# A change to a kernel

A Trainium2 kernel in Tile. Each change is traced through the code before it is run; then its result is given, and at the end why.

## The inputs

From the reference program:

~~~python
kernel_name = 'mk_adj_preln_d2_adj_512_d2737d'
def setup_inputs(seed: int = 0):
    np.random.seed(seed)
    _w = jnp.asarray
    def _rec_inputs():
        import jax
        import jax.numpy as jnp
        _gk = jax.random.key(seed)
        x = 7.22e-05 + 1 * jax.random.normal(jax.random.fold_in(_gk, 1), (64, 256, 512), jnp.float32)
        _a = jax.random.bernoulli(jax.random.fold_in(_gk, 2), 0.03125, (256, 256))
        _af = _a.astype(jnp.float32)
        adj = _af
        return x, adj
    x, adj = _rec_inputs()
    def _L0_gnn_setup():
        import jax, jax.numpy as jnp
        import numpy as np
        B, N, D = (8, 2048, 512)
        key = jax.random.key(seed)
        k1, k2, k3, k4, k5 = jax.random.split(key, 5)
        neuron_states = jax.random.normal(k1, (B, N, D), dtype=jnp.float32)
        adjacency = jax.random.randint(k2, (N, N), 0, 2).astype(jnp.float32)
        scale = 1.0 / np.sqrt(D)
        Wq = jax.random.normal(k3, (D, D), dtype=jnp.float32) * scale
        Wk = jax.random.normal(k4, (D, D), dtype=jnp.float32) * scale
        Wv = jax.random.normal(k5, (D, D), dtype=jnp.float32) * scale
        return {'neuron_states': neuron_states, 'adjacency': adjacency, 'Wq': Wq, 'Wk': Wk, 'Wv': Wv}
    _L0_gnn_all = _L0_gnn_setup()
    _L0_gnn_in = {k: v for k, v in _L0_gnn_all.items() if k in ('Wq', 'Wk', 'Wv', )}
    del _L0_gnn_all
    def _L1_gnn_setup():
        import jax, jax.numpy as jnp
        import numpy as np
        B, N, D, O = (8, 4096, 512, 512)
        key = jax.random.key(seed)
        k1, k2, k3, k4 = jax.random.split(key, 4)
        x = jax.random.normal(k1, (B, N, D), dtype=jnp.float32)
        adj = jax.random.uniform(k2, (N, N), dtype=jnp.float32)
        weight = jax.random.normal(k3, (D, O), dtype=jnp.float32) * 0.02
        bias = jax.random.normal(k4, (O,), dtype=jnp.float32) * 0.02
        return {'x': x, 'adj': adj, 'weight': weight, 'bias': bias}
    _L1_gnn_all = _L1_gnn_setup()
    _L1_gnn_in = {k: v for k, v in _L1_gnn_all.items() if k in ('weight', 'bias', )}
    del _L1_gnn_all
    return {
        "x": x,
        "adj": adj,
        "L0_gnn_Wq": _L0_gnn_in["Wq"],
        "L0_gnn_Wk": _L0_gnn_in["Wk"],
        "L0_gnn_Wv": _L0_gnn_in["Wv"],
        "L1_gnn_weight": _L1_gnn_in["weight"],
        "L1_gnn_bias": _L1_gnn_in["bias"],
    }
~~~

## The kernel

This version passes the check below.

~~~python
from contextlib import ExitStack
import concourse.bass as bass
import concourse.tile as tile
from concourse import mybir
from concourse.bass import ts
from concourse.masks import make_identity
from concourse._compat import with_exitstack
F32 = mybir.dt.float32
F32R = mybir.dt.float32r
I32 = mybir.dt.int32
AF = mybir.ActivationFunctionType
ALU = mybir.AluOpType
EngineType = mybir.EngineType
EPS = 1e-5
@with_exitstack
def kernel_body(
    ctx: ExitStack,
    tc: tile.TileContext,
    x: bass.AP,
    adj: bass.AP,
    wq: bass.AP,
    wk: bass.AP,
    wv: bass.AP,
    weight: bass.AP,
    bias: bass.AP,
    out: bass.AP,
):
    nc = tc.nc
    P = 128
    B, N, D = x.shape
    DC = D // P
    NC = N // P
    NB = 2
    TC = NB * NC
    T = NB * N
    NP = B // NB
    HD = D // 2
    HT_ = T // 2
    HC = DC // 2
    S = 32
    xs = x.rearrange("(i b) (c p) d -> i p b c d", b=NB, p=P)
    outs = out.rearrange("(i b) (c p) d -> i p b c d", b=NB, p=P)
    const = ctx.enter_context(tc.tile_pool(name="const", bufs=1))
    twice = ctx.enter_context(tc.tile_pool(name="twice", bufs=2))
    work = ctx.enter_context(tc.tile_pool(name="work", bufs=1))
    small = ctx.enter_context(tc.tile_pool(name="small", bufs=3))
    ps_m = ctx.enter_context(tc.tile_pool(name="ps_m", bufs=8, space=bass.MemoryType.PSUM))
    X, H, HL, G, V, R, H2, Y, HL2, Y2, second_h = ({} for _ in range(11))
    ring = [const.tile([P, NB, NC, D], F32, name=f"x_ring{n}") for n in range(5)]
    blocks = const.tile([P, TC, DC, P], F32, name="blocks")
    v_room = const.tile([P, D], F32, name="v_room")
    def load(i, queue=nc.sync):
        X[i] = ring[i % len(ring)]
        queue.dma_start(out=X[i], in_=xs[i])
    wq_sb = work.tile([P, DC, D], F32, tag="g", name="wq_sb")
    wk_sb = twice.tile([P, DC, D], F32, tag="v", name="wk_sb")
    wv_sb = work.tile([P, DC, D], F32, tag="h2", name="wv_sb")
    adj_sb = work.tile([P, NC, N], F32, tag="placed", name="adj_sb")
    w_sb = const.tile([P, DC, D], F32, name="w_sb")
    bias_bc = const.tile([P, D], F32, name="bias_bc")
    nc.scalar.dma_start(out=adj_sb, in_=adj.rearrange("(c p) n -> p c n", p=P))
    for e in range(DC):
        nc.sync.dma_start(out=wq_sb[:, e], in_=wq[e * P : (e + 1) * P, :])
        nc.scalar.dma_start(out=wk_sb[:, e], in_=wk[e * P : (e + 1) * P, :])
    load(0)
    ones = const.tile([P, 1], F32, name="ones")
    nc.gpsimd.memset(ones, 1.0)
    warm = work.tile([P, P], F32, tag="turned", name="warm")
    nc.gpsimd.memset(warm, 0.0)
    ident = const.tile([P, P], F32, name="ident")
    make_identity(nc, ident)
    def load_wv():
        nc.scalar.dma_start(out=wv_sb, in_=wv.rearrange("(c p) d -> p c d", p=P))
    def load_w_and_bias():
        nc.scalar.dma_start(out=w_sb, in_=weight.rearrange("(c p) d -> p c d", p=P))
        nc.scalar.dma_start(
            out=bias_bc, in_=bass.AP(tensor=bias.tensor, offset=bias.offset, ap=[[0, P], [1, D]])
        )
    def flat(t):
        return t.rearrange("p b c d -> p (b c) d")
    def right_blocks(w):
        return lambda j, k: w[:, j * HC : (j + 1) * HC, k * HD : (k + 1) * HD]
    def right_operands(b, t):
        sub = nc.vector.tensor_sub
        diff = t[3] if len(t) > 3 else b(0, 1)
        steps = [
            lambda: sub(t[1], b(1, 1), b(0, 1)),
            lambda: sub(diff, b(0, 1), b(0, 0)),
            lambda: sub(t[0], b(1, 1), diff),
            lambda: sub(t[2], b(1, 0), t[0]),
        ]
        return {1: b(0, 0), 2: b(1, 0), 3: b(1, 1), 4: t[2], 5: diff, 6: t[0], 7: t[1]}, steps
    def weight_operands(w, name):
        t = const.tile([P, 3, HC, HD], F32, name=f"{name}_t")
        return right_operands(right_blocks(w), [t[:, n] for n in range(3)])
    def second_right(right, name):
        factors, steps = {}, []
        for n in (2, 3):
            t = const.tile([P, 3, P], F32, name=f"{name}_t{n}")
            factors[n], more = right_operands(
                lambda j, k, f=right[n]: f[:, j, ts(k, P)], [t[:, r] for r in range(3)]
            )
            steps += more
        return factors, steps
    def run(steps):
        for step in steps:
            step()
    def left_blocks(at):
        return lambda i, j: at[:, j * HC : (j + 1) * HC, i]
    def left_factors(a, s):
        v = nc.vector
        total = s[3] if len(s) > 3 else a(1, 0)
        steps = [
            lambda: v.tensor_sub(s[0], a(0, 0), a(1, 0)),
            lambda: v.tensor_add(total, a(1, 0), a(1, 1)),
            lambda: v.tensor_sub(s[1], total, a(0, 0)),
            lambda: v.tensor_sub(s[2], a(0, 1), s[1]),
        ]
        return {1: a(0, 0), 2: a(0, 1), 3: s[2], 4: a(1, 1), 5: total, 6: s[1], 7: s[0]}, steps
    def left_operands(pool, at, tag, i):
        s = pool.tile([P, 3, HC, HT_], F32, tag=tag, name=f"{tag}_{i}")
        return left_factors(left_blocks(at), [s[:, n] for n in range(3)])
    def winograd_steps(product, take, early=False):
        bank_a = ps_m.tile([P, 512], F32, tag="pm", name="bank_a")
        bank_c = ps_m.tile([P, 512], F32, tag="pm", name="bank_c")
        bank_b = ps_m.tile([P, 512], F32, tag="pm", name="bank_b")
        order = [
            (bank_a, 1, True, 0, 0, True),
            (bank_c, 5, True, 1, 1, True),
            (bank_a, 6, False, 0, 1, True),
            (bank_c, 3, False, 0, 1, False),
            (bank_a, 7, False, 1, 1, False),
            (bank_b, 2, True, 0, 0, False),
            (bank_a, 4, False, 1, 0, True),
        ]
        if early:
            order.insert(1, order.pop(5))
        def step(bank, n, start, i, k, first):
            product(bank, n, start)
            take(i, k, bank, first)
        return [(lambda args=args: step(*args)) for args in order]
    def two_levels(product, take, matmul, add):
        bank_a = ps_m.tile([P, 512], F32, tag="pm", name="bank_a")
        bank_c = ps_m.tile([P, 512], F32, tag="pm", name="bank_c")
        bank_d = ps_m.tile([P, 512], F32, tag="pm", name="bank_d")
        bank_e = ps_m.tile([P, 512], F32, tag="pm", name="bank_e")
        by_k = bank_d.rearrange("p (k s n) -> p k s n", k=2, s=2)
        at_b, at_c = by_k[:, :, 0], by_k[:, :, 1]
        at_a = bank_e[:, : 2 * P].rearrange("p (k n) -> p k n", k=2)
        def both(at, n, start=False):
            for k in range(2):
                matmul(at[:, k], k + 2, n, start and k == 0)
        def a1():
            product(bank_a, 1, True)
            take(0, 0, bank_a, True)
        def c5():
            product(bank_c, 5, True)
            take(1, 1, bank_c, True)
        def a6():
            product(bank_a, 6, False)
            take(0, 1, bank_a, True)
        def c():
            take(0, 1, bank_c, False)
        def a7():
            product(bank_a, 7, False)
            take(1, 1, bank_a, False)
        def a4():
            product(bank_a, 4, False)
            take(1, 0, bank_a, True)
        def g1():
            both(at_a, 1, True)
            both(at_c, 5, True)
            add(0, 0, at_a)
            add(1, 1, at_c)
        def g2():
            both(at_a, 6)
            both(at_c, 3)
            add(0, 1, at_a)
        def g3():
            both(at_a, 7)
            both(at_b, 2)
            add(1, 1, at_a)
            add(0, None, bank_d)
        def g4():
            both(at_a, 4)
            add(1, 0, at_a)
        return dict(a1=a1, c5=c5, a6=a6, c=c, a7=a7, a4=a4, g1=g1, g2=g2, g3=g3, g4=g4)
    def winograd(product, take, side={}, early=False):
        run_steps(winograd_steps(product, take, early), side)
    def run_steps(steps, side):
        for at, step in enumerate(steps):
            step()
            run(side.get(at, ()))
    def product_tokens_moving(left, right):
        def product(bank, n, start):
            for e in range(HC):
                for d in range(HC):
                    nc.tensor.matmul(
                        bank[:, e * HT_ : (e + 1) * HT_], right[n][:, d, ts(e, P)], left[n][:, d, :],
                        start=(start and e == 0 and d == 0), stop=(d == HC - 1),
                        skip_group_check=True,
                    )
        return product
    def product_weights_moving(left, right):
        def product(bank, n, start):
            for b in range(NB):
                for d in range(HC):
                    nc.tensor.matmul(
                        bank[:, b * HD : (b + 1) * HD], left[n][:, d, ts(b, P)], right[n][:, d, :],
                        start=(start and b == 0 and d == 0), stop=(d == HC - 1),
                        skip_group_check=True,
                    )
        return product
    def product_of_tokens(left, right):
        def product(bank, n, start):
            for b in range(NB):
                for d in range(HC):
                    nc.tensor.matmul(
                        bank[:, ts(b, P)], right[n][:, d, ts(b, P)], left[n][:, d, ts(b, P)],
                        start=(start and b == 0 and d == 0), stop=(d == HC - 1),
                        skip_group_check=True,
                    )
        return product
    def norm(src):
        st = small.tile([P, TC, 6], F32, tag="st", name="st")
        mv = small.tile([P, TC, 2], F32, tag="mv", name="mv")
        rs = small.tile([P, TC], F32, tag="rs", name="rs")
        nb = small.tile([P, TC], F32, tag="nb", name="nb")
        def chunk(c):
            nc.vector.bn_stats(st[:, c, :], src[:, c, :])
            nc.vector.bn_aggr(mv[:, c, :], st[:, c, :])
        def root():
            nc.vector.tensor_scalar(rs, mv[:, :, 1], 0.0, EPS, op0=ALU.max, op1=ALU.add)
            nc.scalar.activation(rs, rs, AF.Sqrt)
        def end():
            nc.vector.reciprocal(rs, rs)
            nc.vector.scalar_tensor_tensor(nb, mv[:, :, 0], -1.0, rs, op0=ALU.mult, op1=ALU.mult)
        def relu(dst, c):
            nc.scalar.activation(
                dst, src[:, c, :], AF.Relu, bias=nb[:, c : c + 1], scale=rs[:, c : c + 1]
            )
        return [(lambda c=c: chunk(c)) for c in range(TC)], root, end, relu
    def norm_by_scalar(src):
        sm = small.tile([P, TC], F32, tag="sm", name="sm")
        sq = small.tile([P, TC], F32, tag="sq", name="sq")
        rs = small.tile([P, TC], F32, tag="rs", name="rs")
        nb = small.tile([P, TC], F32, tag="nb", name="nb")
        scratch = blocks.rearrange("p c d e -> p (c d e)")[:, 3 * D :]
        def total(c):
            nc.scalar.activation(scratch, src[:, c, :], AF.Copy, accum_out=sm[:, c : c + 1])
        def mean():
            nc.vector.tensor_single_scalar(sm, sm, -1.0 / D, op=ALU.mult)
        def square(c):
            nc.scalar.activation(
                scratch, src[:, c, :], AF.Square, bias=sm[:, c : c + 1], accum_out=sq[:, c : c + 1]
            )
        def root():
            nc.vector.tensor_scalar(sq, sq, 0.0, EPS * D, op0=ALU.max, op1=ALU.add)
            nc.scalar.activation(rs, sq, AF.Sqrt, scale=1.0 / D)
        def end():
            nc.vector.reciprocal(rs, rs)
            nc.vector.tensor_tensor(nb, sm, rs, ALU.mult)
        def relu(dst, c):
            nc.scalar.activation(
                dst, src[:, c, :], AF.Relu, bias=nb[:, c : c + 1], scale=rs[:, c : c + 1]
            )
        def each(f):
            return [(lambda c=c: f(c)) for c in range(TC)]
        return each(total), mean, each(square), root, end, relu
    def ln0(i):
        if i == 0:
            H[i] = blocks.rearrange("p c d e -> p c (d e)")
        else:
            H[i] = work.tile([P, TC, D], F32, tag="hy", name=f"h_{i}")
        h = H[i]
        chunks, root, end, relu = norm(flat(X[i]))
        return chunks, root, end, [(lambda c=c: relu(h[:, c, :], c)) for c in range(TC)]
    def relus_of_h(i, relu):
        H[i] = h = work.tile([P, TC, D], F32, tag="hy", name=f"h_{i}")
        return [(lambda c=c: relu(h[:, c, :], c)) for c in range(TC)]
    def new_ht(i):
        hh = twice.tile([P, DC * NC + 3 * HC, HT_], F32, tag="ht", name=f"ht_{i}")
        ht = hh[:, : DC * NC].rearrange("p (d h) n -> p d h n", h=NC)
        pair = hh[:, DC * NC : DC * NC + 2 * HC].rearrange("p (d e) n -> p d e n", e=2)
        HL[i], sums = left_factors(left_blocks(ht), [hh[:, DC * NC + 2 * HC :], pair[:, :, 1], pair[:, :, 0]])
        def second():
            room = work.tile([P, 4, 2, P], F32, tag="hs2", name=f"hs2_{i}")
            two = hh[:, HC * NC : DC * NC + 2 * HC].rearrange("p (w d e) n -> p w d e n", w=2, e=2)
            factors, steps = left_factors(
                lambda b, d: two[:, :, d, 0, ts(b, P)], [room[:, n] for n in range(4)]
            )
            HL2[i] = {k: {n: f[:, k - 2] for n, f in factors.items()} for k in (2, 3)}
            return steps
        second_h[i] = second
        return ht, sums
    def transposes_by_matmul(i):
        h = H.pop(i)
        ht, sums = new_ht(i)
        for d in range(DC):
            pt = ps_m.tile([P, T], F32, tag="pm", name="pt")
            for half in range(NC):
                for b in range(NB):
                    nc.tensor.transpose(
                        pt[:, ts(half * NB + b, P)], h[:, b * NC + half, ts(d, P)], ident
                    )
            nc.scalar.copy(ht[:, d].rearrange("p h t -> p (h t)"), pt)
        return sums
    def place_blocks(i):
        h = H.pop(i)
        hv = h.rearrange("p c (d e) -> p c d e", e=P)
        for j in range(P // S):
            for k in range(P // S):
                nc.sync.dma_start(
                    out=blocks[ts(j, S), :, :, ts(k, S)], in_=hv[ts(k, S), :, :, ts(j, S)]
                )
    def transpose_blocks(i):
        ht, sums = new_ht(i)
        by_half = blocks.rearrange("p (b h) d n -> p b h d n", b=NB)
        def step(d, half):
            nc.vector.transpose(
                ht[:, d, half].rearrange("p (b n) -> p b n", b=NB), by_half[:, :, half, d]
            )
        return [(lambda d=d, k=k: step(d, k)) for d in range(DC) for k in range(NC)], sums
    def g_product(i):
        g = work.tile([P, DC, NC, HT_], F32, tag="g", name=f"g_{i}")
        G[i] = g
        def take(t, k, bank, first):
            dst = g[:, k * HC : (k + 1) * HC, t, :]
            src = bank.rearrange("p (e t) -> p e t", e=HC)
            if first:
                nc.scalar.copy(dst, src)
            else:
                nc.vector.tensor_add(dst, src, dst)
        return product_tokens_moving(HL[i], m_right), take
    def project_g(i, side={}):
        winograd(*g_product(i), side)
    def g_by_two_levels(i):
        product, take = g_product(i)
        g = G[i].rearrange("p (k e) t n -> p k e t n", k=2)
        def matmul(out, k, n, start):
            nc.tensor.matmul(
                out, m_second[k][n], HL2[i][k][n], start=start, stop=True, skip_group_check=True
            )
        def add(b, e, sums):
            if e is None:
                dst, sums = G_all[:, :, 0, ts(b, P)], sums.rearrange("p (c n) -> p c n", c=DC)
            else:
                dst = g[:, :, e, 0, ts(b, P)]
            nc.vector.tensor_add(dst, sums, dst)
        G_all = G[i]
        return two_levels(product, take, matmul, add)
    def spare_blocks():
        room = blocks.rearrange("p c d e -> p (c d e)")
        return [room[:, ts(n, 512)].rearrange("p (a b) -> p a b", a=2) for n in range(3)]
    def g_operands(i, room=None):
        g = G[i]
        if room is None:
            t = work.tile([P, 3, HC, HT_], F32, tag="ys", name=f"gt_{i}")
            room = [t[:, n] for n in range(3)]
        G[i], steps = right_operands(lambda j, k: g[:, j * HC : (j + 1) * HC, k], room)
        return steps
    def v_products(i):
        V[i] = twice.tile([P, NB, NC, D], F32, tag="v", name=f"v_{i}")
        def take(t, k, bank, first):
            dst = V[i][:, :, t, k * HD : (k + 1) * HD]
            src = bank.rearrange("p (b e) -> p b e", b=NB)
            if first:
                nc.scalar.copy(dst, src)
            else:
                nc.vector.tensor_add(dst, src, dst)
        return product_weights_moving(HL[i], wv_right), take
    def project_v(i, side={}):
        winograd(*v_products(i), side)
    def second_weights_moving(left, right, x):
        def matmul(out, k, n, start):
            nc.tensor.matmul(
                out, left[k][n], right[k][n], start=start, stop=True, skip_group_check=True
            )
        def add(b, e, sums):
            if e is None:
                dst = x[:, b, 0, :]
            else:
                dst = x[:, b, 0, :].rearrange("p (k e n) -> p k e n", k=2, e=2)[:, :, e]
            nc.vector.tensor_add(dst, sums, dst)
        return matmul, add
    def v_by_two_levels(i):
        products = v_products(i)
        return two_levels(*products, *second_weights_moving(HL2[i], wv_second, V[i]))
    def scores(i, side={}, by_matmul=False, inside=False):
        left, right = HL.pop(i), G.pop(i)
        rel = work.tile([P, NB, NC, N], F32, tag="rel", name=f"rel_{i}")
        placed = work.tile([P, NB, NC, NC, P], F32, tag="placed", name=f"placed_{i}")
        turned = work.tile([P, NB, NC, NC, P], F32, tag="turned", name=f"turned_{i}")
        rn = small.tile([P, NB, NC], F32, tag="rn", name="rn")
        R[i] = turned, rel, placed
        def take(t, k, bank, first):
            dst = rel[:, :, k, ts(t, P)]
            src = bank[:, :HT_].rearrange("p (b m) -> p b m", b=NB)
            if first:
                nc.scalar.copy(dst, src)
            else:
                nc.vector.tensor_add(dst, src, dst)
        def mask(k):
            nc.vector.tensor_mul(
                rel[:, :, k], rel[:, :, k], adjt_sb[:, k : k + 1, :].to_broadcast([P, NB, N])
            )
        def square_sum(b, k):
            nc.scalar.activation(
                placed[:, b, k].rearrange("p t n -> p (t n)"), rel[:, b, k], AF.Square,
                accum_out=rn[:, b, k : k + 1],
            )
        def root():
            nc.scalar.activation(rn, rn, AF.Sqrt)
        def inverse():
            nc.vector.reciprocal(rn, rn)
        def scale(b, k):
            nc.scalar.activation(rel[:, b, k], rel[:, b, k], AF.Copy, scale=rn[:, b, k : k + 1])
        def place():
            rv = rel.rearrange("p b k (t m) -> p (b k t) m", m=P)
            pv = placed.rearrange("p b k t n -> p (b k t) n")
            for j in range(P // S):
                for k in range(P // S):
                    nc.sync.dma_start(out=pv[ts(j, S), :, ts(k, S)], in_=rv[ts(k, S), :, ts(j, S)])
        def turn(b, k):
            nc.vector.transpose(turned[:, b, :, k], placed[:, b, k])
        def each(f):
            return [(lambda b=b, k=k: f(b, k)) for k in range(NC) for b in range(NB)]
        def turn_at_once():
            for b in range(NB):
                pt = ps_m.tile([P, T], F32, tag="pm", name="pr")
                for t in range(NC):
                    for k in range(NC):
                        nc.tensor.transpose(
                            pt[:, ts(t * NC + k, P)], rel[:, b, k, ts(t, P)], ident
                        )
                nc.scalar.copy(turned[:, b].rearrange("p t k n -> p (t k n)"), pt)
        masks, squares = [lambda: mask(0), lambda: mask(1)], each(square_sum)
        if inside:
            side = by_slot(side, {5: masks[1:], 6: squares[2:]})
            masks, squares = masks[:1], squares[:2]
        winograd(product_of_tokens(left, right), take, side)
        if by_matmul:
            return masks, squares, root, inverse, rn, turn_at_once
        return (
            masks, squares, root, inverse, each(scale), place,
            each(turn),
        )
    def attend(i, side={}, scale=None):
        rel, v, xt = R.pop(i)[0], flat(V.pop(i)), flat(X[i])
        for b in range(NB):
            for n in range(NC):
                c = b * NC + n
                pm = ps_m.tile([P, 512], F32, tag="pm", name="pu")
                for m in range(NC):
                    nc.tensor.matmul(
                        pm[:, :D], rel[:, b, m, n], v[:, b * NC + m, :],
                        start=(m == 0), stop=(m == NC - 1),
                    )
                if scale is None:
                    nc.vector.tensor_add(xt[:, c, :], pm[:, :D], xt[:, c, :])
                else:
                    nc.vector.scalar_tensor_tensor(
                        xt[:, c, :], pm[:, :D], scale[:, b, n : n + 1], xt[:, c, :],
                        op0=ALU.mult, op1=ALU.add,
                    )
                run(side.get(c, ()))
    def attend_operands(i):
        turned, rel, placed = R.pop(i)
        v, spare = V.pop(i), placed.rearrange("p b k t n -> p (b k t n)")
        t = [
            r.rearrange("p (b n) -> p b n", b=NB) for r in (spare[:, :D], v_room, spare[:, D:])
        ]
        room = rel.rearrange("p b k m -> p (b k m)")
        left, left_steps = left_factors(
            lambda n, m: turned[:, :, m, n],
            [room[:, ts(j, HT_)].rearrange("p (b n) -> p b n", b=NB) for j in range(3)],
        )
        right, right_steps = right_operands(
            lambda m, k: v[:, :, m, ts(k, HD)], t
        )
        R[i] = left, right
        return right_steps, left_steps
    def attend_steps(i):
        xt, (left, right) = X[i], R.pop(i)
        def product(bank, n, start):
            for b in range(NB):
                nc.tensor.matmul(
                    bank[:, ts(b, HD)], left[n][:, b], right[n][:, b],
                    start=(start and b == 0), stop=True, skip_group_check=True,
                )
        def take(t, k, bank, first):
            dst = xt[:, :, t, ts(k, HD)]
            nc.vector.tensor_add(dst, bank.rearrange("p (b e) -> p b e", b=NB), dst)
        return winograd_steps(product, take)
    def attend_and_v(i, mixed, v, side):
        one, five, six, three, seven, two, four = attend_steps(i)
        run_steps([
            lambda: run([one, mixed["g4"]]),
            lambda: run([five, v["g1"]]),
            lambda: run([six, v["a7"]]),
            lambda: run([three, v["g2"]]),
            lambda: run([two, v["a4"]]),
            lambda: run([seven, v["g3"]]),
            lambda: run([four, v["g4"]]),
        ], side)
    def ln1(i, exact):
        xt = flat(X[i])
        chunks, root, end, relu = norm(xt)
        H2[i] = work.tile([P, 2, TC, D], F32R if exact else F32, tag="h2", name=f"h2_{i}")
        dst, whole_h = H2[i], {}
        if not exact:
            H2[i] = dst[:, 0]
        def relu_of(c):
            if exact:
                if not whole_h:
                    room = work.tile([P, 2, D], F32, tag="turned", name="h2c")
                    whole_h.update((n, room[:, n % 2]) for n in range(TC))
            relu(whole_h[c] if exact else dst[:, 0, c, :], c)
        def upper(c):
            if exact:
                nc.scalar.copy(dst[:, 0, c, :], whole_h[c])
        def lower(c):
            if exact:
                nc.vector.tensor_sub(dst[:, 1, c, :], whole_h[c], dst[:, 0, c, :].bitcast(F32))
        def each(f):
            return [(lambda c=c: f(c)) for c in range(TC)]
        return chunks, root, end, each(relu_of), each(upper), each(lower)
    def add_bias(i):
        xt = flat(X[i])
        add = nc.gpsimd.tensor_tensor
        return [
            (lambda c=c: add(xt[:, c, :], xt[:, c, :], bias_bc, ALU.add)) for c in range(TC)
        ]
    def gather_steps(i, exact):
        h2 = H2.pop(i)
        if exact:
            terms = [(h2[:, s], adjt_r[:, m, :], m) for m in range(NC) for s in range(2)]
        else:
            terms = [(h2, adjt_sb[:, m, :], m) for m in range(NC)]
        y = work.tile([P, DC, NC, NB, P], F32, tag="hy", name=f"yt_{i}")
        def step(b, d0):
            pm = ps_m.tile([P, 2, N], F32, tag="pm", name="py")
            for d in range(2):
                for n, (left, right, m) in enumerate(terms):
                    nc.tensor.matmul(
                        pm[:, d, :], left[:, b * NC + m, ts(d0 + d, P)], right,
                        start=(n == 0), stop=(n == len(terms) - 1),
                    )
            nc.scalar.copy(
                y[:, d0 : d0 + 2, :, b, :], pm.rearrange("p d (h n) -> p d h n", h=NC)
            )
        Y[i], sums = left_operands(work, y.rearrange("p d h b n -> p d h (b n)"), "ys", i)
        return [(lambda b=b, d0=d0: step(b, d0)) for d0 in range(0, DC, 2) for b in range(NB)], sums
    def gather(i, exact, side={}):
        steps, sums = gather_steps(i, exact)
        run_steps(steps, side)
        return sums
    def second_of_y(i, pool_tag="h2"):
        room = work.tile([P, 2, 3, P], F32, tag=pool_tag, name=f"ys2_{i}")
        factors, steps = {}, []
        for k in (2, 3):
            factors[k], more = left_factors(
                lambda b, d, f=Y[i][k]: f[:, d, ts(b, P)], [room[:, k - 2, n] for n in range(3)]
            )
            steps.append(more)
        Y2[i] = factors
        return steps[0][:2] + steps[1][:2] + steps[0][2:] + steps[1][2:]
    def mix_by_two_levels(i):
        xt = X.pop(i)
        last = i + 1 == NP
        def take(t, k, bank, first):
            block = (slice(None), slice(None), t, slice(k * HD, (k + 1) * HD))
            nc.vector.tensor_add(xt[block], bank.rearrange("p (b e) -> p b e", b=NB), xt[block])
            if last and (t, k) not in ((0, 0), (0, 1)):
                taken.append((t, k))
                if taken.count((t, k)) == (2 if k else 1):
                    nc.sync.dma_start(out=outs[i][block], in_=xt[block])
        taken = []
        product = product_weights_moving(Y.pop(i), w_right)
        matmul, add = second_weights_moving(Y2.pop(i), w_second, xt)
        steps = two_levels(product, take, matmul, add)
        def third():
            steps_g3()
            if last:
                nc.sync.dma_start(out=outs[i][:, 0, 0, :], in_=xt[:, 0, 0, :])
        def fourth():
            steps_g4()
            if last:
                nc.sync.dma_start(out=outs[i][:, 1, 0, :], in_=xt[:, 1, 0, :])
            else:
                nc.gpsimd.dma_start(out=outs[i], in_=xt)
        steps_g3, steps_g4 = steps["g3"], steps["g4"]
        steps.update(g3=third, g4=fourth)
        return steps
    def by_slot(*works):
        side = {}
        for work_items in works:
            for n, items in work_items.items():
                side[n] = side.get(n, []) + list(items)
        return side
    def layer_1(parts):
        root, end, relus, uppers, lowers = parts
        return {
            0: [root, end, relus[0], relus[1]],
            1: [uppers[0], uppers[1]],
            2: [lowers[0], relus[2], lowers[1], relus[3]],
            3: [uppers[2], uppers[3]],
            4: [lowers[2]],
            5: [lowers[3]],
        }
    def before_pairs():
        root_table = small.tile([P, 1], F32, tag="rt", name="root_table")
        nc.scalar.activation(root_table, ones, AF.Sqrt)
        pz = ps_m.tile([P, 512], F32, tag="pm", name="pz")
        for _ in range(8):
            nc.tensor.matmul(pz[:, :P], warm, warm, start=True, stop=True)
        m_left, left_steps = left_operands(
            work, wq_sb.rearrange("p c (h n) -> p c h n", h=NC), "ys", "m"
        )
        wk_t = work.tile([P, 4, HC, HD], F32, tag="hy", name="wk_t")
        m_factors, right_steps = right_operands(right_blocks(wk_sb), [wk_t[:, n] for n in range(4)])
        low = work.tile([P, NC * N], I32, tag="rel", name="low")
        stats, root, end, relus = ln0(0)
        def look():
            nc.vector.tensor_single_scalar(
                low, adj_sb.rearrange("p c n -> p (c n)").bitcast(I32), 0xFFF, op=ALU.bitwise_and
            )
            nc.vector.tensor_reduce(low_max, low, axis=mybir.AxisListType.X, op=ALU.max)
            pf = ps_m.tile([P, 512], F32, tag="pm", name="pf")
            nc.tensor.matmul(pf[0:1, 0:1], low_max, ones, start=True, stop=True)
            nc.vector.tensor_copy(low_any, pf[0:1, 0:1])
        def transpose_adj():
            pt = ps_m.tile([P, 512], F32, tag="pm", name="pta")
            for m in range(NC):
                for n in range(NC):
                    nc.tensor.transpose(
                        pt[:, m * N + n * P : m * N + (n + 1) * P], adj_sb[:, n, ts(m, P)], ident
                    )
            nc.scalar.copy(adjt_sb, pt[:, : NC * N].rearrange("p (m n) -> p m n", m=NC))
        def transpose_wv():
            for d in range(DC):
                pt = ps_m.tile([P, 512], F32, tag="pm", name="ptw")
                for e in range(DC):
                    nc.tensor.transpose(pt[:, ts(e, P)], wv_sb[:, e, ts(d, P)], ident)
                if d < HC:
                    nc.scalar.copy(wvt_sb[:, d, :], pt[:, :D])
                else:
                    nc.vector.tensor_copy(wvt_sb[:, d, :], pt[:, :D])
        def take(t, k, bank, first):
            dst = m_sb[:, t * HC : (t + 1) * HC, k * HD : (k + 1) * HD]
            src = bank.rearrange("p (c e) -> p c e", c=HC)
            if first:
                nc.scalar.copy(dst, src)
            else:
                nc.vector.tensor_add(dst, src, dst)
        look()
        transpose_adj()
        run([right_steps[1], left_steps[0], left_steps[1]])
        winograd(product_weights_moving(m_left, m_factors), take, {
            0: [load_wv],
            1: [left_steps[2], right_steps[2]],
            2: stats[0:2] + [lambda: load(1, nc.scalar)],
            3: [left_steps[3]] + stats[2:4] + [root, right_steps[0], lambda: load(2, nc.scalar)],
            4: [end] + relus + [right_steps[3]],
            5: m_steps[0:3] + [transpose_wv],
            6: m_steps[3:4],
        }, early=True)
    adjt_sb = const.tile([P, NC, N], F32, name="adjt_sb")
    adjt_r = const.tile([P, NC, N], F32R, name="adjt_r")
    low_max = const.tile([P, 1], F32, name="low_max")
    low_any = const.tile([1, 1], I32, name="low_any")
    m_sb = const.tile([P, DC, D], F32, name="m_sb")
    wvt_sb = const.tile([P, DC, D], F32, name="wvt_sb")
    m_right, m_steps = weight_operands(m_sb, "m")
    wv_right, wv_steps = weight_operands(wvt_sb, "wv")
    w_right, w_steps = weight_operands(w_sb, "w")
    m_second, m_second_steps = second_right(m_right, "m2")
    wv_second, wv_second_steps = second_right(wv_right, "wv2")
    w_second, w_second_steps = second_right(w_right, "w2")
    in_order = {EngineType.PE, EngineType.DVE, EngineType.Activation}
    with tc.manual_schedule(engines=in_order):
        before_pairs()
    inexact = nc.values_load(low_any[0:1, 0:1], min_val=0, max_val=P * 0xFFF)
    assert NP > 5
    def pairs(exact):
        with tc.manual_schedule(engines=in_order):
            state = first_pairs(exact)
            for i in range(1, NP - 3):
                state = steady(i, exact, *state)
            last_pairs(exact, *state)
    def g_and_v(i, side):
        g, v = g_by_two_levels(i), v_by_two_levels(i)
        run_steps([
            g["a1"], g["c5"], lambda: run([g["a6"], g["g1"]]), v["a1"],
            lambda: run([g["c"], g["a7"], g["g2"]]), v["c5"], lambda: run([g["a4"], g["g3"]]),
        ], side)
        return g, v
    def mix_and_v(i, g, v, side):
        m = mix_by_two_levels(i)
        run_steps([
            m["a1"], m["c5"], lambda: run([m["a6"], m["c"]]), lambda: run([m["g1"], v["a6"]]),
            lambda: run([m["a7"], m["g2"], g["g4"], v["c"]]), lambda: run([m["a4"], m["g3"]]),
        ], side)
        return m
    def first_pairs(exact):
        sums = transposes_by_matmul(0)
        stats, root, end, relus = ln0(1)
        run(sums)
        project_g(0, {
            0: stats[0:1] + [lambda: load(3, nc.scalar)],
            1: stats[1:2] + [lambda: load(4, nc.scalar)],
            2: stats[2:4] + [root, load_w_and_bias], 3: [end] + relus,
            4: wv_steps[0:2], 5: wv_steps[2:3], 6: wv_steps[3:4],
        })
        place_blocks(1)
        turned1, sums1 = transpose_blocks(1)
        gs = g_operands(0)
        stats, root, end, relus = ln0(2)
        project_v(0, {
            0: gs[0:2], 1: gs[2:3] + stats[0:1], 2: gs[3:4] + stats[1:2], 3: stats[2:3],
            4: stats[3:4] + [root], 5: [end], 6: turned1[0:2],
        })
        masks, squares, norm_root, inverse, scales, place, turns = scores(0, {
            0: turned1[2:4], 1: turned1[4:6], 2: turned1[6:8], 3: relus[0:1] + sums1[0:1],
            4: relus[1:2] + sums1[1:2], 5: relus[2:3], 6: relus[3:4],
        })
        place_blocks(2)
        stats, root, end, relus = ln0(3)
        project_g(1, {
            0: sums1[2:4] + masks[0:1], 1: masks[1:2] + squares[0:2] + stats[0:1],
            2: squares[2:4] + stats[1:2], 3: [norm_root] + stats[2:3],
            4: [inverse] + scales + [place] + stats[3:4] + [root], 5: [end] + w_steps[0:2],
            6: w_steps[2:4] + w_second_steps[0:4],
        })
        gs = g_operands(1)
        turned2, sums2 = transpose_blocks(2)
        project_v(1, {
            0: gs[0:2], 1: gs[2:3] + turned2[0:2], 2: gs[3:4] + turned2[2:4] + relus[0:2],
            3: turned2[4:6] + relus[2:4],
            4: turned2[6:8] + m_second_steps[0:4],
            5: m_second_steps[4:8] + turns[0:2], 6: turns[2:4],
        })
        place_blocks(3)
        masks, squares, norm_root, inverse, scales, place, turns = scores(1, {
            0: sums2[0:1], 1: sums2[1:2], 2: sums2[2:3], 3: sums2[3:4], 4: w_second_steps[4:8],
        })
        stats, *parts = ln1(0, exact)
        h_second = second_h.pop(2)()
        attend(0, by_slot({c: [stats[c]] for c in range(TC)}, {
            0: masks[0:1], 1: masks[1:2] + squares[0:2], 2: squares[2:4] + [norm_root],
        }))
        turned3, sums3 = transpose_blocks(3)
        if exact:
            nc.vector.tensor_copy(adjt_r, adjt_sb)
        g, v = g_and_v(2, by_slot(layer_1(parts), {
            1: h_second + [inverse], 2: turned3[0:4], 3: scales + [place] + turned3[4:8],
            4: add_bias(0), 5: sums3[0:2],
        }))
        v_steps, rel_steps = attend_operands(1)
        y_products, y_steps = gather_steps(0, exact)
        run_steps(y_products, {
            0: wv_second_steps[0:4], 1: wv_second_steps[4:8], 2: y_steps[0:1], 3: v_steps[0:1],
        })
        y_second = second_of_y(0)
        totals, mean, row_squares, *norm0 = norm_by_scalar(flat(X[4]))
        run(y_steps[1:2])
        mixed = mix_and_v(0, g, v, {
            0: y_steps[2:4] + totals[0:2], 1: y_second[0:4] + totals[2:4],
            2: y_second[4:8] + [mean] + row_squares[0:2], 3: v_steps[1:2] + row_squares[2:4],
            4: turns + rel_steps[0:2] + norm0[0:2], 5: rel_steps[2:4] + v_steps[2:3] + sums3[2:4],
        })
        return norm0[2], v_steps[3:4], mixed, v
    def steady(i, exact, relu0, v_last, mixed, v):
        gs = g_operands(i + 1)
        relus0 = relus_of_h(i + 3, relu0)
        stats, root, end, relus, uppers, lowers = ln1(i, exact)
        halves = [stats[b * NC + t] for t in range(NC) for b in range(NB)]
        attend_and_v(i, mixed, v, {
            0: relus0[0:2] + v_last, 1: relus0[2:4] + gs[0:1], 2: gs[1:2],
            3: gs[2:3], 4: gs[3:4] + halves[0:1], 5: halves[1:2],
        })
        place_blocks(i + 3)
        if i + 4 < NP:
            load(i + 4)
        HL2.pop(i + 1)
        h_second = second_h.pop(i + 2)()
        masks, squares, norm_root, inverse, scales, place, turns = scores(i + 1, {
            0: halves[2:3], 1: halves[3:4] + h_second[0:1], 2: [root] + h_second[1:4],
            3: [end] + relus[0:1], 4: relus[1:2],
        }, inside=True)
        turned, sums = transpose_blocks(i + 3)
        v_steps, rel_steps = attend_operands(i + 1)
        g, v = g_and_v(i + 2, {
            0: masks + squares + [norm_root] + turned[0:4] + [inverse] + scales + [place],
            1: uppers[0:2] + lowers[0:2],
            2: relus[2:4],
            3: uppers[2:4] + turned[4:8],
            4: lowers[2:3] + sums[0:1] + add_bias(i),
            5: lowers[3:4] + sums[1:3], 6: sums[3:4] + v_steps[0:1],
        })
        y_products, y_steps = gather_steps(i, exact)
        run_steps(y_products, {0: v_steps[1:2], 2: y_steps[0:1], 3: turns})
        y_second = second_of_y(i)
        totals, row_squares, mean, root0, end0, relu0 = [], [], [], [], [], None
        if i + 4 < NP:
            totals, *middle, relu0 = norm_by_scalar(flat(X[i + 4]))
            mean, row_squares, root0, end0 = [middle[0]], middle[1], [middle[2]], [middle[3]]
        run(y_steps[1:2])
        mixed = mix_and_v(i, g, v, {
            0: y_steps[2:4] + totals[0:2], 1: y_second[0:4] + totals[2:4],
            2: y_second[4:8] + mean + row_squares[0:2],
            3: rel_steps[0:2] + row_squares[2:4], 4: root0 + rel_steps[2:4] + end0,
            5: v_steps[2:3],
        })
        return relu0, v_steps[3:4], mixed, v
    def last_pairs(exact, relu0, v_last, mixed, v):
        a, b, c = NP - 3, NP - 2, NP - 1
        gs = g_operands(b)
        stats, root, end, relus, uppers, lowers = ln1(a, exact)
        halves = [stats[e * NC + t] for t in range(NC) for e in range(NB)]
        attend_and_v(a, mixed, v, {
            0: v_last, 1: gs[0:1], 2: gs[1:2], 3: gs[2:3], 4: gs[3:4] + halves[0:1],
            5: halves[1:2],
        })
        h_second = second_h.pop(c)()
        masks, squares, norm_root, inverse, scales, place, turns = scores(b, {
            0: halves[2:3], 1: halves[3:4] + h_second[0:1], 2: [root] + h_second[1:4],
            3: [end] + relus[0:1], 4: relus[1:2],
        }, inside=True)
        g, v = g_and_v(c, {
            0: masks + squares + [norm_root, inverse] + scales + [place],
            1: uppers[0:2] + lowers[0:2],
            2: relus[2:4],
            3: uppers[2:4],
            4: lowers[2:3] + add_bias(a),
            5: lowers[3:4],
        })
        y_steps = gather(a, exact)
        g["g4"]()
        gs = g_operands(c, spare_blocks())
        run_steps([v["a6"], v["g1"], v["a7"], v["g2"], v["a4"], v["g3"]], {
            0: gs[0:2] + [v["c"]], 1: gs[2:3], 2: gs[3:4], 3: y_steps[0:1], 4: y_steps[1:3],
            5: y_steps[3:4] + turns,
        })
        y_second = second_of_y(a, "hs2")
        masks, squares, norm_root, inverse, rn, turn_at_once = scores(
            c, {0: [v["g4"]], 1: y_second[0:4], 2: y_second[4:8]}, by_matmul=True
        )
        stats, *parts = ln1(b, exact)
        attend(b, by_slot({n: [stats[n]] for n in range(TC)}, {
            0: masks[0:1], 1: masks[1:2] + squares[0:2], 2: squares[2:4], 3: [norm_root],
        }))
        m = mix_by_two_levels(a)
        root, end, relus, uppers, lowers = parts
        run_steps([
            m["a1"], m["c5"], lambda: run([m["a6"], m["c"]]), m["g1"], m["a7"], m["g2"], m["a4"],
            m["g3"],
        ], {
            0: [root], 1: [inverse, end] + relus[0:2], 2: uppers[0:2],
            3: lowers[0:1] + relus[2:3], 4: lowers[1:2] + relus[3:4],
            5: uppers[2:4] + add_bias(b), 6: lowers[2:3], 7: lowers[3:4],
        })
        turn_at_once()
        m["g4"]()
        y_products, y_steps = gather_steps(b, exact)
        run_steps(y_products, {2: y_steps[0:1]})
        y_second = second_of_y(b, "hs2")
        stats, *parts = ln1(c, exact)
        attend(c, {
            0: [stats[0], y_steps[1]], 1: [stats[1], y_steps[2]], 2: [stats[2], y_steps[3]],
            3: [stats[3]],
        }, rn)
        m = mix_by_two_levels(b)
        root, end, relus, uppers, lowers = parts
        run_steps([
            m["a1"], m["c5"], lambda: run([m["a6"], m["c"]]), m["g1"], m["a7"], m["g2"], m["a4"],
            m["g3"],
        ], {
            0: y_second[0:4] + [root], 1: y_second[4:8] + [end] + relus[0:2] + uppers[0:2],
            3: lowers[0:1] + relus[2:3], 4: lowers[1:2] + relus[3:4],
            5: uppers[2:4] + add_bias(c), 6: lowers[2:3], 7: lowers[3:4],
        })
        y_products, y_steps = gather_steps(c, exact)
        run_steps(y_products, {0: [m["g4"]], 2: y_steps[0:1]})
        y_second = second_of_y(c, "hs2")
        run(y_steps[1:2])
        m = mix_by_two_levels(c)
        run_steps([
            m["a1"], m["c5"], m["g1"], lambda: run([m["a6"], m["c"]]), m["g2"], m["a7"], m["g3"],
            m["a4"], m["g4"],
        ], {0: y_steps[2:4] + y_second[0:4] + y_second[4:8]})
    first = dict(X), H[0]
    with tc.If(inexact < 1) as either:
        pairs(True)
    X.update(first[0])
    H[0] = first[1]
    with either.Else():
        pairs(False)
_INS = ["x", "adj", "L0_gnn_Wq", "L0_gnn_Wk", "L0_gnn_Wv", "L1_gnn_weight", "L1_gnn_bias"]
_OUTS = [((64, 256, 512), "float32")]
def kernel(**inputs):
    import numpy as _np
    import concourse.bacc as _bacc
    import concourse.tile as _tile
    from concourse import mybir as _mybir
    from concourse.bass_utils import run_bass_kernel_spmd as _run
    nc = _bacc.Bacc("TRN2", target_bir_lowering=False, num_devices=1)
    arrays, args = {}, []
    for name in _INS:
        a = _np.ascontiguousarray(inputs[name])
        arrays[f"in_{name}_dram"] = a
        args.append(nc.dram_tensor(f"in_{name}_dram", a.shape, _mybir.dt.from_np(a.dtype), kind="ExternalInput").ap())
    for i, (shape, dtype) in enumerate(_OUTS):
        dt = _mybir.dt.from_np(_np.dtype(dtype))
        args.append(nc.dram_tensor(f"out_{i}_dram", shape, dt, kind="ExternalOutput").ap())
    with _tile.TileContext(nc) as tc:
        kernel_body(tc, *args)
    r = _run(nc, [arrays], core_ids=[0])
    got = tuple(r.results[0][f"out_{i}_dram"] for i in range(len(_OUTS)))
    return got[0]
~~~

## The check

Each version is built for the chip and then run in the instruction-level simulator with its race detector on. The run must end, and the outputs must be finite and agree with the reference within bounds. A version can fail by a data race, a semaphore race, a deadlock, NaN or inf, wrong values, a read of memory that it has not written, or a refusal by the build. The simulator fills memory that was never written with NaN and refuses most reads of bytes that still belong to an earlier tile. Tile gives a tile its slot at its first write; tiles of one tag take their slots in the order in which the code first writes them, while other ready work may be reordered; a deadlock over slots is found when the kernel is built.

## Change 1, to the kernel above

~~~diff
--- before.py
+++ after.py
@@ -80,9 +80,10 @@
         return t.rearrange("p b c d -> p (b c) d")
     def right_blocks(w):
         return lambda j, k: w[:, j * HC : (j + 1) * HC, k * HD : (k + 1) * HD]
-    def right_operands(b, t):
-        sub = nc.vector.tensor_sub
+    def right_operands(b, t, engine=nc.vector):
         diff = t[3] if len(t) > 3 else b(0, 1)
+        def sub(out, x, y):
+            engine.tensor_tensor(out, x, y, ALU.subtract)
         steps = [
             lambda: sub(t[1], b(1, 1), b(0, 1)),
             lambda: sub(diff, b(0, 1), b(0, 0)),
@@ -98,7 +99,7 @@
         for n in (2, 3):
             t = const.tile([P, 3, P], F32, name=f"{name}_t{n}")
             factors[n], more = right_operands(
-                lambda j, k, f=right[n]: f[:, j, ts(k, P)], [t[:, r] for r in range(3)]
+                lambda j, k, f=right[n]: f[:, j, ts(k, P)], [t[:, r] for r in range(3)], nc.gpsimd
             )
             steps += more
         return factors, steps
@@ -614,8 +615,12 @@
         pz = ps_m.tile([P, 512], F32, tag="pm", name="pz")
         for _ in range(8):
             nc.tensor.matmul(pz[:, :P], warm, warm, start=True, stop=True)
-        m_left, left_steps = left_operands(
-            work, wq_sb.rearrange("p c (h n) -> p c h n", h=NC), "ys", "m"
+        m_rooms = work.tile([P, 3, HC, HT_], F32, tag="ys", name="m_rooms")
+        m_room = work.tile([P, 4, 2, P], F32, tag="hs2", name="m_room")
+        m_room = m_room.rearrange("p a b n -> p (a b n)")[:, : HC * HT_]
+        m_left, left_steps = left_factors(
+            left_blocks(wq_sb.rearrange("p c (h n) -> p c h n", h=NC)),
+            [m_rooms[:, n] for n in range(3)] + [m_room.rearrange("p (c n) -> p c n", c=HC)],
         )
         wk_t = work.tile([P, 4, HC, HD], F32, tag="hy", name="wk_t")
         m_factors, right_steps = right_operands(right_blocks(wk_sb), [wk_t[:, n] for n in range(4)])
@@ -655,12 +660,12 @@
                 nc.vector.tensor_add(dst, src, dst)
         look()
         transpose_adj()
-        run([right_steps[1], left_steps[0], left_steps[1]])
+        run([right_steps[1], left_steps[1]])
         winograd(product_weights_moving(m_left, m_factors), take, {
-            0: [load_wv],
-            1: [left_steps[2], right_steps[2]],
-            2: stats[0:2] + [lambda: load(1, nc.scalar)],
-            3: [left_steps[3]] + stats[2:4] + [root, right_steps[0], lambda: load(2, nc.scalar)],
+            0: [load_wv, left_steps[2], right_steps[2]],
+            1: [left_steps[3], left_steps[0]],
+            2: [right_steps[0]] + stats[0:1] + [lambda: load(1, nc.scalar)],
+            3: stats[1:4] + [root, lambda: load(2, nc.scalar)],
             4: [end] + relus + [right_steps[3]],
             5: m_steps[0:3] + [transpose_wv],
             6: m_steps[3:4],
@@ -730,19 +735,20 @@
             0: sums1[2:4] + masks[0:1], 1: masks[1:2] + squares[0:2] + stats[0:1],
             2: squares[2:4] + stats[1:2], 3: [norm_root] + stats[2:3],
             4: [inverse] + scales + [place] + stats[3:4] + [root], 5: [end] + w_steps[0:2],
-            6: w_steps[2:4] + w_second_steps[0:4],
-        })
+            6: w_steps[2:4],
+        })
+        run(m_second_steps + w_second_steps)
         gs = g_operands(1)
         turned2, sums2 = transpose_blocks(2)
         project_v(1, {
             0: gs[0:2], 1: gs[2:3] + turned2[0:2], 2: gs[3:4] + turned2[2:4] + relus[0:2],
             3: turned2[4:6] + relus[2:4],
-            4: turned2[6:8] + m_second_steps[0:4],
-            5: m_second_steps[4:8] + turns[0:2], 6: turns[2:4],
+            4: turned2[6:8], 5: turns[0:2], 6: turns[2:4] + sums2[0:1],
         })
         place_blocks(3)
+        run(wv_second_steps)
         masks, squares, norm_root, inverse, scales, place, turns = scores(1, {
-            0: sums2[0:1], 1: sums2[1:2], 2: sums2[2:3], 3: sums2[3:4], 4: w_second_steps[4:8],
+            0: sums2[1:2], 1: sums2[2:3], 2: sums2[3:4],
         })
         stats, *parts = ln1(0, exact)
         h_second = second_h.pop(2)()
@@ -753,13 +759,13 @@
         if exact:
             nc.vector.tensor_copy(adjt_r, adjt_sb)
         g, v = g_and_v(2, by_slot(layer_1(parts), {
-            1: h_second + [inverse], 2: turned3[0:4], 3: scales + [place] + turned3[4:8],
-            4: add_bias(0), 5: sums3[0:2],
+            1: h_second + [inverse], 2: turned3[0:4], 3: scales + [place],
+            4: add_bias(0) + turned3[4:6], 5: turned3[6:8], 6: sums3[0:1],
         }))
         v_steps, rel_steps = attend_operands(1)
         y_products, y_steps = gather_steps(0, exact)
         run_steps(y_products, {
-            0: wv_second_steps[0:4], 1: wv_second_steps[4:8], 2: y_steps[0:1], 3: v_steps[0:1],
+            0: sums3[1:3], 1: sums3[3:4], 2: y_steps[0:1], 3: v_steps[0:1],
         })
         y_second = second_of_y(0)
         totals, mean, row_squares, *norm0 = norm_by_scalar(flat(X[4]))
@@ -767,7 +773,7 @@
         mixed = mix_and_v(0, g, v, {
             0: y_steps[2:4] + totals[0:2], 1: y_second[0:4] + totals[2:4],
             2: y_second[4:8] + [mean] + row_squares[0:2], 3: v_steps[1:2] + row_squares[2:4],
-            4: turns + rel_steps[0:2] + norm0[0:2], 5: rel_steps[2:4] + v_steps[2:3] + sums3[2:4],
+            4: turns + rel_steps[0:2] + norm0[0:2], 5: rel_steps[2:4] + v_steps[2:3],
         })
         return norm0[2], v_steps[3:4], mixed, v
     def steady(i, exact, relu0, v_last, mixed, v):
@@ -853,12 +859,11 @@
         m = mix_by_two_levels(a)
         root, end, relus, uppers, lowers = parts
         run_steps([
-            m["a1"], m["c5"], lambda: run([m["a6"], m["c"]]), m["g1"], m["a7"], m["g2"], m["a4"],
+            m["a1"], m["c5"], m["a6"], m["g1"], lambda: run([m["a7"], m["c"]]), m["g2"], m["a4"],
             m["g3"],
         ], {
             0: [root], 1: [inverse, end] + relus[0:2], 2: uppers[0:2],
-            3: lowers[0:1] + relus[2:3], 4: lowers[1:2] + relus[3:4],
-            5: uppers[2:4] + add_bias(b), 6: lowers[2:3], 7: lowers[3:4],
+            4: lowers[0:2] + relus[2:4], 5: uppers[2:4] + add_bias(b), 7: lowers[2:4],
         })
         turn_at_once()
         m["g4"]()
@@ -873,12 +878,11 @@
         m = mix_by_two_levels(b)
         root, end, relus, uppers, lowers = parts
         run_steps([
-            m["a1"], m["c5"], lambda: run([m["a6"], m["c"]]), m["g1"], m["a7"], m["g2"], m["a4"],
+            m["a1"], m["c5"], m["a6"], m["g1"], lambda: run([m["a7"], m["c"]]), m["g2"], m["a4"],
             m["g3"],
         ], {
             0: y_second[0:4] + [root], 1: y_second[4:8] + [end] + relus[0:2] + uppers[0:2],
-            3: lowers[0:1] + relus[2:3], 4: lowers[1:2] + relus[3:4],
-            5: uppers[2:4] + add_bias(c), 6: lowers[2:3], 7: lowers[3:4],
+            4: lowers[0:2] + relus[2:4], 5: uppers[2:4] + add_bias(c), 7: lowers[2:4],
         })
         y_products, y_steps = gather_steps(c, exact)
         run_steps(y_products, {0: [m["g4"]], 2: y_steps[0:1]})
@@ -886,9 +890,9 @@
         run(y_steps[1:2])
         m = mix_by_two_levels(c)
         run_steps([
-            m["a1"], m["c5"], m["g1"], lambda: run([m["a6"], m["c"]]), m["g2"], m["a7"], m["g3"],
-            m["a4"], m["g4"],
-        ], {0: y_steps[2:4] + y_second[0:4] + y_second[4:8]})
+            m["a1"], m["c5"], m["a6"], m["g1"], lambda: run([m["a7"], m["c"]]), m["g2"], m["a4"],
+            m["g3"], m["g4"],
+        ], {0: y_steps[2:4], 1: y_second})
     first = dict(X), H[0]
     with tc.If(inexact < 1) as either:
         pairs(True)
~~~

### Trace

1. Hunks, in order.
- `right_operands`: gains `engine=nc.vector`; `sub` becomes `engine.tensor_tensor(out, x, y, ALU.subtract)`.
- `second_right`: passes `nc.gpsimd`, so the 8 subtractions for each of `m2`, `wv2`, `w2` move to Pool.
- `before_pairs`: `m_left` takes rooms from tag "ys" and a fourth room from tag "hs2"; `left_steps`, `right_steps` and `stats` move between slots.
- `first_pairs`: `m_second_steps`, `w_second_steps`, `wv_second_steps` move to bulk `run` calls; `sums2`, `turned3`, `sums3` are re-slotted.
- `last_pairs`: in three mixes the steps change order; `lowers` and `relus` are re-slotted.

2. New operands. The Pool subtractions take `f[:, j, ts(k, P)]` and `t[:, r]`: [128,128] fp32 in SBUF. The PSUM page of the Trainium skill bars GpSimd from PSUM; no PSUM tile appears here. The form matches `add(xt[:, c, :], xt[:, c, :], bias_bc, ALU.add)` on the same engine. Every operand starts at partition 0, so each Pool core reads and writes only its own 16 partitions. The warning about one Q7 core reading another's stale output does not arise: `sub(t[0], b(1, 1), diff)` stays within a core's 16 partitions. The name `ALU.subtract` is new in this file, and no printed line proves it; it is the plain operation behind `tensor_sub`.

3. Shapes of the new room. `m_room` [P,4,2,128] flattens to 1024 and is cut to `HC * HT_` = 2*256 = 512, then viewed as [P,2,256]. `left_blocks(...)(i, j)` gives `at[:, j*2:(j+1)*2, i]`, [P,2,256]. They match. Only the 512 written elements are read, so the other 512 unwritten ones do no harm. The tag "hs2" already has tiles of this size, so space does not grow.

4. Does the "hs2" slot block? `m_room` is read as left factor 5, in product 5 and by `left_steps[2]`, all inside `before_pairs`. The next first write of an "hs2" tile comes from `h_second` at slot 1 of `g_and_v(2, ...)`, long after. "ys" keeps its old succession: `m_rooms`, then `gt_0`. No cycle.

5. Operands against use in `before_pairs`. With `early=True`, `order.insert(1, order.pop(5))` gives the order 1, 2, 5, 6, 3, 7, 4 at indices 0 to 6.
- Left: 5 needs step 1; 6 needs step 2; 3 needs step 3; 7 needs step 0.
- Right: 5 needs step 1; 6 needs step 2; 7 needs step 0; 4 needs step 3.

Before index 0: right 1, left 1. After index 0: left 2, right 2. After index 1: left 3, left 0. After index 2: right 0. After index 4: right 3. Product 5 (index 2), 6 (index 3), 3 (index 4), 7 (index 5), 4 (index 6) all find their factors written. Products 1 and 2 use raw blocks.

6. Is left 0 too late, since `total` once overwrote `a(1, 0)`? Formerly `s` held three rooms, so `total = a(1, 0)` and step 0 had to precede step 1. Now `s[3]` is `m_room`, so `a(1, 0)` stays intact and step 0 reads the original. Closed by `total = s[3] if len(s) > 3 else a(1, 0)`. The stats are split [0:1] and [1:4], and `root` follows all four.

7. The second-level right operands are destructive. Each has three rooms, so `diff = b(0, 1)` and a quadrant of `m_right[2]` or `m_right[3]` is overwritten. Would a one-level product still need them? `m_right[2]`, `[3]` are last used whole in `project_g(1)`; `run(m_second_steps + w_second_steps)` stands after it. `wv_right[2]`, `[3]` are last used whole in `project_v(1)`; `run(wv_second_steps)` stands after that. `w_right[2]`, `[3]` never enter a one-level product: the mixes take 1, 5, 6, 7, 4. Before `w_second_steps`, `w_steps[0:2]` run at slot 5 and `w_steps[2:4]` at slot 6 of `project_g(1)`, so `sub(t[2], b(1, 0), t[0])` still reads the unaltered block.

8. Pool is absent from `in_order`. Can Pool overtake those readers? The accesses are ordinary tile accesses outside any critical section, and Tile tracks read-write order per tile, so matmuls on `m_sb` hold the Pool write, and `g1` waits for Pool's results. Pool's other work here, `add_bias(0)`, depends on nothing that waits back on it. No cycle is seen.

9. Coverage: each of the three lists has 8 steps (two factors times four), and the bulk runs take all 8. First uses: `m_second` at `g["g1"]` of `g_and_v(2)`, `w_second` at `m["g1"]` of the first mix, `wv_second` at `v["g1"]` in `steady(1)`. All come later in the code. Both If branches call `first_pairs`, so each writes its own.

10. The moved `sums2`, `turned3`, `sums3`. `turned2` finishes at slot 4 of `project_v(1)`; `sums2[0:1]` runs at slot 6, then 1, 2, 3 in `scores(1)`. `h_second` follows. `turned3`: 0:4 at slot 2, 4:6 at slot 4, 6:8 at slot 5, then `sums3[0:1]` at slot 6; `g_and_v` has seven steps, so slot 6 exists. `sums3[1:3]` and `[3:4]` run in gather slots 0 and 1. In-place step 1 still follows step 0. Does `scratch`, the tail of `blocks`, get overwritten before `turned3` reads it? `totals[0:2]` is in the later mix, slot 0; closed.

11. Mix order, pairs a and b: a1, c5, a6, g1, a7+c, g2, a4, g3. Bank_a accumulates 1, 6, 7, 4 with a take after each; the running sums are unchanged. Bank_c holds only product 5 from `c5` until `c`, and no later matmul touches it. `at_a` goes g1, g2, g3, g4. In bank_d, `g1` clears with `start and k == 0`; `g3` writes `at_b` without start, onto bits still clear in those columns, since only `at_c` columns were written. By the skill's PSUM page they overwrite. First writes keep the order a, c, e, d; four of eight slots are in use, with bank_c held one step longer.

12. Two-slot room `whole_h` (`room[:, n % 2]`): relus 0, 1 at slot 1; uppers 0, 1 at slot 2 (slot 1 for pair b); then slot 4 has `lowers[0:2] + relus[2:4]`, so readers precede the overwrite. Uppers 2, 3 at slot 5, lowers 2, 3 at slot 7. `add_bias` follows the last relu read of `xt`. `turn_at_once` first writes `turned_c` after slot 7, so the tag "turned" passes on in order.

13. The last pair: `y_steps[2:4]` then `y_second` after index 0; `a6` is index 2, `g1` index 3. `second_of_y` overwrites parts of factors 2 and 3 only, which the one-level products skip. Outputs: block (1,1) is stored after its second take in `a7`, block (1,0) after `a4`. Row t=0 for b=0 is stored in `g3`, after a1, a6, c, g1, g2; for b=1 in `g4`. `c` stands at index 4, before both stores.

14. Weighing. No fault was met. The riskiest new access is Pool's in-place write of `m_right[2]`/`[3]` while PE may still read them; it closes with `run(m_second_steps + w_second_steps)` standing after `project_g(1)` under Tile's tracking. The residue is the unproved `ALU.subtract` spelling and slot effects unseen in the builder. The forecast is a pass.

Verdict before the run: it passes the check (chance of passing: 90 in 100).

### Result

The version passed the check. It also gave the right result on a Trainium2 chip.

## Why change 1 passed

A near version deadlocked:

~~~text
DeadlockException: Deadlock detected!
Tile turned_31_12834 (needed by I-12976, InstTensorCopy from kernel.py::437) is waiting for a slot of tag 'turned' of pool 'work' (bufs=1); all of that tag's slots are held by h2c_12940.
If the tiles on a line above must be live at the same time, raise bufs= for their tag or give some of them another tag.
  line 919, in kernel: with _tile.TileContext(nc) as tc:
~~~

From that version to this one:

~~~diff
--- before.py
+++ after.py
@@ -860,13 +860,14 @@
         root, end, relus, uppers, lowers = parts
         run_steps([
-            m["a1"], m["c5"], m["a6"], m["g1"], lambda: run([m["a7"], m["c"]]), m["g2"],
-            turn_at_once, m["a4"], m["g3"],
+            m["a1"], m["c5"], m["a6"], m["g1"], lambda: run([m["a7"], m["c"]]), m["g2"], m["a4"],
+            m["g3"],
         ], {
             0: [root], 1: [inverse, end] + relus[0:2], 2: uppers[0:2],
-            4: lowers[0:2] + relus[2:4], 6: uppers[2:4] + add_bias(b), 7: lowers[2:3],
-            8: lowers[3:4],
-        })
+            4: lowers[0:2] + relus[2:4], 5: uppers[2:4] + add_bias(b), 7: lowers[2:4],
+        })
+        turn_at_once()
+        m["g4"]()
         y_products, y_steps = gather_steps(b, exact)
-        run_steps(y_products, {0: [m["g4"]], 2: y_steps[0:1]})
+        run_steps(y_products, {2: y_steps[0:1]})
         y_second = second_of_y(b, "hs2")
         stats, *parts = ln1(c, exact)
~~~

The version holds because pair 31's `turned` tile is first written only after pair 30's `h2c` is finished. Both use tag `turned`, bufs=1.

In the exact branch `relu_of` writes `h2c`, and `uppers` and `lowers` read it. In this version `uppers[2:4]` run at slot 5 and `lowers[2:4]` at slot 7, the last step of eight. `turn_at_once()` stands after `run_steps`, so its first write meets a free slot.

The near version put `turn_at_once` in the list as index 6. A step runs before its side work, so its `nc.scalar.copy` into `turned` came ahead of `uppers[2:4]` at 6 and `lowers` at 7 and 8. `in_order` holds ScalarE to code order: the copy waits for `h2c`'s release, and that release waits for `uppers[2:4]`, queued behind the copy on the same engine. The message names `turned_31` as waiting and `h2c` as holder; that the blocked later readers are these `uppers` and `lowers` is read from the code. The build found the cycle, so no program reached a chip.

The rule comes from the code and the message: with one slot, no access of the old tile may be queued behind the new tile's first write on the same in-order engine, nor depend on that write or on work behind it.

The Pool move also holds: `run(m_second_steps + w_second_steps)` follows `project_g(1)`, and `run(wv_second_steps)` follows `project_v(1)`.

The trace in hindsight. Step 12 decided it: "`turn_at_once` first writes `turned_c` after slot 7" is the order the near version broke. Step 14 instead called the Pool in-place write the riskiest; that access closes as steps 7 and 8 say.

Step 11 is false in one count for pairs a and b: "with bank_c held one step longer". There `c` moves from index 2 to index 4, two steps. Four `ps_m` banks of a mix against eight slots still leave room.

Step 13 misplaces one item: `y_steps[2:4]` run after index 0, but the list reads `{0: y_steps[2:4], 1: y_second}`, so `y_second` runs after index 1. Its first reader is `g1` at index 3, so the conclusion stands.

The pass settles step 2's doubt over `ALU.subtract`: it builds and runs on Pool. Step 8 rested on Tile's ordering of Pool against the in-order engines; the pass, on the chip too, agrees.

To carry over. When a call that first writes a tile of a one-slot tag is moved among in-order steps, list every later access of the tile now holding that slot; each that is on the engine of that first write, or depends on work behind it, must come before the call in the code, counting that side work runs after its step.
